# A change to a kernel

A Trainium2 kernel in raw Bass. Each change is traced through the code before it is run; then its result is given, and at the end why.

## The inputs

From the reference program:

~~~python
kernel_name = 'mk_adj_preln_d4_adj_r2_87f797'
~~~

The reference program's inputs, by name, type and shape:

~~~text
x: float32 [4096, 256]
adj: float32 [4096, 4096]
L0_gnn_weightr: float32 [256, 256]
L0_gnn_weightd: float32 [256, 256]
L0_gnn_bias: float32 [256]
L1_gnn_W1: float32 [512, 256]
L1_gnn_W2: float32 [512, 256]
L2_gnn_W: float32 [256, 256]
L2_gnn_b: float32 [256]
L3_gnn_W: float32 [256, 256]
L3_gnn_a: float32 [512, 1]
L3_gnn_wtrans: float32 [512, 256]
~~~

## The kernel

This version passes the check below. Parts that the changes do not touch are left out, as marked.

~~~python
import concourse.bass as bass
from concourse import mybir
from contextlib import ExitStack
P = 128
def gnn_stack(nc, x_in, adj_t, adj, w_gcn, b_gcn, w_conv1, w_conv2, w_gcn2, b_gcn2,
              w_att_t, a_att, w_trans, out):
    f32, f16, bf16, u8, i32 = (mybir.dt.float32, mybir.dt.float16, mybir.dt.bfloat16,
                               mybir.dt.uint8, mybir.dt.int32)
    ALU, ACT, AX = mybir.AluOpType, mybir.ActivationFunctionType, mybir.AxisListType
    N, F = x_in.shape
    NT = N // P
    CH = 512
    NC = N // CH
    TPC = CH // P
    FB = F // P
    PANELS = 2
    GROUPS = NT // PANELS
    STAGES = 4
# ... lines 19 to 25 stand in the diff
    EVACS = [2, 2, 2, 1]
    KB = [4, 4, 4, 2]
    EARLY = 5
# ... lines 29 to 35 left out
    with ctx:
        def sb(name, shape, dt):
            return ctx.enter_context(nc.sbuf_tensor(name, shape, dt))
        def sem(name):
            return ctx.enter_context(nc.semaphore(name))
        Y_WORDS = NT * 2 * YW
        big = sb("big", [P, Y_WORDS + NT * CH], f32)
        feat = sb("feat", [P, NT * F], f32)
        work = sb("work", [P, 10240], f32)
        def words(t, lo, n):
            return t[:, lo:lo + n]
# ... lines 47 to 55 left out
        w_sb = words(work, 8192, 1024).rearrange("p (k f) -> p k f", k=4)
        wa_rows = words(work, 8192 + 2 * F, 2 * F).rearrange("p (s f) -> p s f", s=2)
        bias_row = words(work, 9216, F)
        y_tmp = words(work, 9216 + F, F)
        hs32 = words(work, 9216 + 2 * F, 2 * F).rearrange("p (s f) -> p s f", s=2)
        piece = words(work, 0, NQ * PANELS * CH).rearrange("p (q j n) -> p q j n", q=NQ, j=PANELS)
        piece16 = words(work, 8192, PANELS * CH).bitcast(bf16).rearrange("p (s j n) -> p s j n", s=2, j=PANELS)
# ... lines 63 to 72 stand in the diff
        junk = words(feat, 6144, HALF // 4).bitcast(u8)
        mean_y = words(feat, 6656, F)
# ... lines 75 to 82 stand in the diff
        rz = att_cols[:, 208:216].rearrange("p (s t) -> p s t", s=2)
        zeros16 = sb("zeros16", [P, P], f16)
        ident16 = sb("ident16", [P, P], f16)
        ident32 = sb("ident32", [P, P], f32)
        first_half2 = sb("first_half2", [P, FB, CH], f32)
# ... lines 88 to 95 left out
        uv_sb = sb("uv_sb", [P, NT, 2], f32)
# ... lines 97 to 108 left out
        ps = ctx.enter_context(nc.psum_tensor("ps", [P, 8, 512], f32))
        def out_slot(t):
            return ps[:, 6 + t // 2, (t % 2) * F:(t % 2 + 1) * F]
        piece_in = [sem(f"piece_in{q}") for q in range(NQ)]
        small_in, weights_in = sem("small_in"), sem("weights_in")
        x_in_s = [sem(f"x_in{s}") for s in range(2)]
        parts_in = [sem(f"parts_in{c}") for c in range(NC)]
        x_out = [sem(f"x_out{s}") for s in range(2)]
        h_out = [sem(f"h_out{s}") for s in range(2)]
        memset_done, consts_ready = sem("memset_done"), sem("consts_ready")
        cast8_done, cast16_done = sem("cast8_done"), sem("cast16_done")
        diag_done = sem("diag_done")
        blk_staged, blk_used, half_saved = sem("blk_staged"), sem("blk_used"), sem("half_saved")
        deg_used, deg_done = sem("deg_used"), sem("deg_done")
        lncol_ready, h0_done = sem("lncol_ready"), sem("h0_done")
        var_ready, std_ready = sem("var_ready"), sem("std_ready")
        wa_ps_ready, wa_ready = sem("wa_ps_ready"), sem("wa_ready")
        wa_rows_ps, wa_rows_ready = sem("wa_rows_ps"), sem("wa_rows_ready")
        dve_step = sem("dve_step")
        scaled_ready, hi_split, split_done = sem("scaled_ready"), sem("hi_split"), sem("split_done")
        panel_ready, group_done = sem("panel_ready"), sem("group_done")
        ht1_ready, evac_done, out_ready = sem("ht1_ready"), sem("evac_done"), sem("out_ready")
        out_used = [sem(f"out_used{l}") for l in range(4)]
        hs_ready, hi_ready, post_done = sem("hs_ready"), sem("hi_ready"), sem("post_done")
        gown_ready, gall_ready = sem("gown_ready"), sem("gall_ready")
        ht_ready, ht_evac, ht_summed = sem("ht_ready"), sem("ht_evac"), sem("ht_summed")
# ... lines 135 to 145 stand in the diff
        last_in, last_out = sem("last_in"), sem("last_out")
        x3_in, fin_ready, fin_out = sem("x3_in"), sem("fin_ready"), sem("fin_out")
        def wait(eng, s, v):
            if not isinstance(v, int) or v > 0:
                eng.wait_ge(s, v)
# ... lines 151 to 154 left out
        def staged(l):
            return l * LG - AHEAD_GROUPS
# ... lines 157 to 161 left out
        H = NC // 2
# ... lines 163 to 181 left out
        def _(sp):
# ... lines 183 to 185 left out
            def load_x(src, c, s):
                sp.dma_start(x_ring[:, s, :, :], chunk_rows(src, c)).then_inc(x_in_s[s], 16)
            def load_weights(l):
                src = [w_gcn, w_conv1, w_conv2, w_gcn2][l]
                sp.dma_start(w_sb[:, 0:KB[l], :], src.rearrange("(k p) f -> p k f", p=P)).then_inc(weights_in, 16)
                if l in (0, 3):
                    sp.dma_start(bias_row, (b_gcn if l == 0 else b_gcn2).partition_broadcast(P)).then_inc(weights_in, 16)
# ... lines 193 to 196 left out
            sp.dma_start(w3t_sb[:, :, :], w_att_t.rearrange("(k p) f -> p k f", p=P)).then_inc(small_in, 16)
            sp.dma_start(a_sb[:, :, :], a_att.rearrange("(k p) f -> p k f", p=P)).then_inc(small_in, 16)
            def pieces(c, first=0):
                for g in range(first, GROUPS):
                    sp.wait_ge(cast8_done, c * GROUPS + (g - NQ + 1))
                    sp.wait_ge(cast16_done, c * GROUPS + (g - NQ + 1))
                    load_piece(c, g)
            pieces(0, NQ)
            with sp.Fori(0, H - 1) as r:
                for s in range(2):
                    pieces(2 * r + s + 1)
                    sp.wait_ge(h0_done, (2 * r + s + 1) * TPC)
                    load_x(x_in, 2 * r + s + 2, s)
            pieces(NC - 1)
            for s in range(2):
                sp.wait_ge(h0_done, (NC - 1 + s) * TPC)
                load_x(x_in, s, s)
            sp.wait_ge(deg_done, NC)
            load_weights(0)
            def reload(l, c):
                sp.wait_ge(group_done, staged(l) + (NC - 1) * GROUPS + (c + 1) * TPC // PANELS)
                sp.wait_ge(h_out[c % 2], 16 * (l * H + c // 2 + 1))
                sp.dma_start(feat32[:, c * TPC:(c + 1) * TPC, :], chunk_rows(hs, c)).then_inc(parts_in[c], 16)
            for l in range(4):
                nxt = {0: None, 1: (2, xs), 2: (3, xs), 3: None}[l]
                def store(c, s):
                    sp.wait_ge(post_done, l * NC + c + 1)
                    if l != 1:
                        sp.dma_start(chunk_rows(xs, c), x_ring[:, s, :, :]).then_inc(x_out[s], 16)
                    sp.dma_start(chunk_rows(hs, c), g_ring[:, s, :, :]).then_inc(h_out[s], 16)
                def refill(c, s, cc):
                    sp.wait_ge(x_out[s], 16 * (X_STORES[l] * H + cc + 1))
                    load_x(x_in if l == 0 else xs, c + 2, s)
                with sp.Fori(0, H - 1) as r:
                    for s in range(2):
                        store(2 * r + s, s)
                        if l != 1:
                            refill(2 * r + s, s, r)
                for c in range(4):
                    reload(l, c)
# ... lines 237 to 241 left out
                if l != 1:
                    for s in range(2):
                        sp.wait_ge(x_out[s], 16 * (X_STORES[l] + 1) * H)
# ... lines 245 to 247 left out
                sp.wait_ge(out_ready, (l + 1) * NT)
                if l < 3:
                    load_weights(l + 1)
            sp.wait_ge(uv_ready, 1)
            for s in range(2):
                sp.dma_start(wt_sb[:, :, s * F:(s + 1) * F],
# ... lines 254 to 289 stand in the diff
            att_loads(NC - 2, False, True)
            for s in range(2):
                sp.wait_ge(x_out[s], 16 * 3 * H)
                sp.wait_ge(h_out[s], 16 * 4 * H)
        @block.gpsimd
        def _(pool):
# ... lines 296 to 305 left out
            pool.wait_ge(panel_ready, staged(4))
            nc.gpsimd.memset(Yb[:, :, :, F:YW], 1.0).then_inc(ones_set, 1)
        @block.scalar
        def _(act):
            def copy(out_, in_, **kw):
                return nc.scalar.activation(out_, in_, ACT.Copy, **kw)
# ... lines 312 to 314 left out
            def first_tile(c, t):
# ... lines 316 to 318 left out
                wait(act, split_done, j - 1)
                nc.scalar.activation(hs32[:, t % 2, :], x_ring[:, c % 2, t, :], ACT.Relu,
                                     bias=shift_c[:, t:t + 1], scale=scale_c[:, t:t + 1]).then_inc(h0_done, 1)
                act.wait_ge(h0_done, j + 1)
                copy(parts[:, j, 0, :], hs32[:, t % 2, :]).then_inc(hi_split, 1)
            values, roots = load_cols[:, 0, :, :], load_cols[:, 1, :, :]
            for c in range(NC):
                for g in range(GROUPS):
                    n = c * GROUPS + g
                    act.wait_ge(piece_in[g % NQ], (n // NQ + 1) * 16)
                    wait(act, deg_used, n - 1)
                    copy(piece16[:, g % 2, :, :], piece[:, g % NQ, :, :]).then_inc(cast16_done, 1)
# ... lines 331 to 334 left out
                    if c == 0 and g == GROUPS - 1:
                        act.wait_ge(wa_ps_ready, 1)
                        copy(wa_sb[:, :, :], ps[:, 3, 0:2 * FB].rearrange("p (k s) -> p k s", s=2)).then_inc(wa_ready, 1)
                    if c == H + 1 and g == 3:
                        act.wait_ge(blk_used, blocks_before(H))
                        copy(first_half1, ps[:, 4:6, :]).then_inc(half_saved, 1)
                    if c == H + 1 and g == 6:
                        copy(first_half2[:, :, :], ps[:, 2:4, :]).then_inc(half_saved, 1)
# ... lines 343 to 345 left out
            def split_hi(j):
                act.wait_ge(scaled_ready, j + 1)
                copy(parts[:, j, 0, :], hs32[:, j % 2, :]).then_inc(hi_split, 1)
            def ht_copy(c):
                if c == 0:
                    act.wait_ge(panel_ready, staged(4))
                act.wait_ge(ht_ready, c + 1)
                k = 2 * (c % 2)
                copy(T_all[:, c, :, :], ps[:, k:k + 2, :]).then_inc(ht_evac, 1)
            act.wait_ge(diag_done, NT)
            for l in range(4):
                def stage_groups(c, lo, hi, l=l):
                    if lo == 0 and l in (1, 3):
                        act.wait_ge(diag_done, c + (NT + 1 if l == 1 else NT + NC + 1))
                    for g in range(lo, hi):
                        n = c * GROUPS + (staged(l) + g)
                        wait(act, group_done, n - (STAGES - 1))
                        copy(stage[:, g % STAGES, :, :],
                             adj8[:, g * PANELS:(g + 1) * PANELS, bass.ts(c, CH)]).then_inc(panel_ready, 1)
                def evac(c, e, s):
# ... lines 366 to 383 left out
                    copy(T_sb[:, 2 * e:2 * e + 2, :], ps[:, bank:bank + 2, :]).then_inc(evac_done, 1)
# ... lines 385 to 387 left out
                def post(c, s, cc, tiles):
                    if tiles[0] == 0:
                        wait(act, h_out[s], cc * 16 + 16 * H * l)
# ... lines 391 to 452 left out
                else:
                    chunk(0, 0, None, staged=7)
                if l > 0:
                    chunk(1, 1, 0)
                    chunk(2, 0, 0)
                with act.Fori(2 if l == 0 else 1, H - 1) as r:
                    chunk(r * 2 + 1, 1, r)
                    chunk(r * 2 + 2, 0, r)
                chunk(NC - 1, 1, H - 1, last=True)
                if l in (0, 2):
                    stage_groups(0, 0, 4, l + 1)
# ... lines 464 to 468 left out
                if l == 2:
                    act.wait_ge(wa_rows_ps, 1)
                    copy(wa_rows, ps[:, 4, :].rearrange("p (s f) -> p s f", s=2)).then_inc(wa_rows_ready, 1)
# ... lines 472 to 480 left out
            for c in range(NC):
                act.wait_ge(vb_ps_ready, c + 1)
                copy(t_row[:, c * CH:(c + 1) * CH], ps[:, 6 + c % 2, :]).then_inc(vb_evac, 1)
            for c in range(EARLY, NC):
                ht_copy(c)
            def rows_copy(s, n):
# ... lines 487 to 496 stand in the diff
                act.wait_ge(y_ps_ready, j + 1)
                copy(Yb[:, j, :, 0:F], ps[:, 2 + j % 2, :].rearrange("p (s f) -> p s f", s=2),
                     scale=1.0 / SC).then_inc(y_evac, 1)
            def averages(c, s):
                act.wait_ge(rz_ready, c * 2 + (s + 1))
                if s == 0:
                    wait(act, fin_out, c * 16)
                else:
                    wait(act, fin_ready, c)
                for t in range(TPC):
                    nc.scalar.activation(R[:, s, t, :], ps[:, 4 * s + t, 0:F], ACT.Copy, scale=rz[:, s, t:t + 1])\
                      .then_inc(att_evac, 1)
            def elu_exp(c):
                D, M = R[:, 0, :, :], R[:, 1, :, :]
                act.wait_ge(elu_in, c + 1)
                nc.scalar.activation(M, D, ACT.Relu, scale=-1.0).then_inc(neg_ready, 1)
                nc.scalar.activation(D, D, ACT.Relu)
                act.wait_ge(neg_ready, c + 1)
                nc.scalar.activation(M, M, ACT.Exp, scale=-1.0).then_inc(elu_out, 1)
            def store_result(c):
                act.wait_ge(fin_ready, c + 1)
# ... lines 518 to 550 stand in the diff
            with act.Fori(1, NC - 1) as c:
                att_chunk(c, False, False)
            att_chunk(NC - 1, False, True)
            for t in range(TPC):
                D, M = R[:, 0, t, :], R[:, 1, t, :]
                act.wait_ge(last_in, t + 1)
                nc.scalar.activation(M, D, ACT.Relu, scale=-1.0).then_inc(neg_ready, 1)
                nc.scalar.activation(D, D, ACT.Relu)
                act.wait_ge(neg_ready, NC + t)
                nc.scalar.activation(M, M, ACT.Exp, scale=-1.0).then_inc(last_out, 1)
            store_result(NC - 1)
            act.wait_ge(fin_out, 16 * NC)
        @block.vector
        def _(dve):
            steps = [0]
            class Chain:
                def __init__(self, turn, per_turn):
                    self.turn, self.per_turn, self.k = turn, per_turn, 0
                def link(self, ins):
                    self.k += 1
                    ins.then_inc(dve_step, 1)
                    dve.wait_ge(dve_step, self.turn * self.per_turn + (steps[0] + self.k))
                def end(self, turns):
                    assert self.k == self.per_turn or turns == 1
                    steps[0] += self.k * turns
            def mean_and_variance(t, link):
                link(nc.vector.bn_aggr(mv[:, t, :], stat[:, t, :]))
            def last_variance(link):
# ... lines 579 to 581 left out
                nc.vector.tensor_scalar(var_e[:, t:TPC], var_c[:, t:TPC], EPS, None, ALU.add).then_inc(var_ready, 1)
# ... lines 583 to 601 left out
            def norm_columns(c):
                of = slice(c * TPC, (c + 1) * TPC)
                left = one_over_root(c + 1, values, roots, inverses, ch.link)
                wait(dve, h0_done, c * TPC)
# ... lines 606 to 618 left out
            def stage_block(n, block, k):
# ... lines 620 to 622 left out
                wait(dve, blk_used, n - 1)
# ... lines 624 to 676 left out
            for l in range(4):
# ... lines 678 to 695 left out
                def post(c, s, cc, ch):
# ... lines 697 to 703 left out
                    dve.wait_ge(x_in_s[s], cc * 16 + 16 * (X_USES[l] * H + 1))
                    for t in range(TPC):
# ... lines 706 to 709 left out
                        else:
                            nc.vector.scalar_tensor_tensor(y_t, o_t, dsc[:, bass.ds(i0 + t, 1)], bias_row,
                                                           ALU.mult, ALU.add).then_inc(out_used[l], 1)
# ... lines 713 to 728 left out
                    def scaled(t):
                        wait(dve, hi_ready, i0 + (HI_BASE[l] + t - 1))
                        nc.vector.tensor_scalar(hs32[:, t % 2, :], x_ring[:, s, t, :], scale_c[:, t:t + 1],
                                                shift_c[:, t:t + 1], ALU.mult, ALU.add).then_inc(hs_ready, 1)
                    scaled(0)
                    for t in range(TPC):
# ... lines 735 to 737 left out
                        lo = nc.vector.scalar_tensor_tensor(h_ring[:, s, t, 1, :], hs32[:, t % 2, :], 0.0,
# ... lines 739 to 741 left out
                        else:
                            lo.then_inc(post_done, 1)
# ... lines 744 to 748 left out
                    if l != 3:
                        if not (l == 0 and isinstance(c, int) and c < AHEAD_CHUNKS):
                            dve.wait_ge(panel_ready, c * GROUPS + (staged(l) + GROUPS))
                        dve.wait_ge(diag_done, NT if l == 0 else NT + NC)
                        dve.wait_ge(blk_used, AHEAD_GROUPS)
                        for t in range(TPC):
                            ins = on_diagonal(i0 + t, ALU.subtract if l == 0 else ALU.add)
                        ins.then_inc(diag_done, 1)
                if l == 2:
                    PER += 2
                ch = Chain(0, PER)
                for s in range(2):
                    post(s, s, 0, ch)
                ch.end(1)
                with dve.Fori(0, H - 1) as r:
                    ch = Chain(r, PER)
                    for s in range(2):
                        post(r * 2 + (2 + s), s, r + 1, ch)
                ch.end(H - 1)
            ch = Chain(0, 0)
            nc.vector.tensor_scalar(uv_sb[:, :, :], uv_sb[:, :, :], 1.0 / SC, None, ALU.mult).then_inc(uv_ready, 1)
            dve.wait_ge(uv_ready, 1)
            for c in range(NC):
                dve.wait_ge(vb_evac, c + 1)
                nc.vector.tensor_reduce(vext[:, 0, c:c + 1], t_row[:, c * CH:(c + 1) * CH], AX.X, ALU.max)
# ... lines 774 to 785 left out
            ch.link(nc.vector.tensor_scalar(t_row, t_row, v_c1, v_r, ALU.subtract, ALU.mult))
            for c in range(NC):
                dve.wait_ge(ht_evac, c + 1)
                nc.vector.tensor_reduce(hsum[:, :, c:c + 1], T_all[:, c, :, :], AX.X, ALU.add).then_inc(ht_summed, 1)
            dve.wait_ge(ht_summed, NC)
# ... lines 791 to 801 stand in the diff
                    nc.vector.tensor_tensor_reduce(out=junk, in0=rows[:, h, :], in1=t_row[:, h * HALF:(h + 1) * HALF],
                                                   scale=1.0, scalar=0.0, op0=ALU.mult, op1=ALU.max,
                                                   accum_out=tmx[:, t, h:h + 1]).then_inc(row_used, 1)
                else:
                    nc.vector.tensor_tensor_reduce(out=junk, in0=rows[:, h, :], in1=t_row[:, h * HALF:(h + 1) * HALF],
                                                   scale=1.0, scalar=-1.0, op0=ALU.subtract, op1=ALU.max,
# ... lines 808 to 814 stand in the diff
                nc.vector.tensor_tensor(vM, tmx[:, :, 0:1].rearrange("p t a -> p a t"),
                                        tmx[:, :, 1:2].rearrange("p t a -> p a t"), ALU.max)
                ch.link(nc.vector.tensor_tensor(vm, tmn[:, :, 0:1].rearrange("p t a -> p a t"),
                                                tmn[:, :, 1:2].rearrange("p t a -> p a t"), ALU.max))
                nc.vector.tensor_scalar(vM, vM, v_R, v_c1, ALU.mult, ALU.add)
# ... lines 820 to 833 stand in the diff
                                                ALU.add))
                if s == 1:
                    ch.link(nc.vector.tensor_scalar(z, z, -1.0, None, ALU.mult))
                nc.vector.reciprocal(z, z).then_inc(rz_ready, 1)
            def summed(c, ch):
                D, M = R[:, 0, :, :], R[:, 1, :, :]
                dve.wait_ge(att_evac, c * 2 * TPC + 2 * TPC)
                ch.link(nc.vector.tensor_tensor(D, D, M, ALU.add))
                for t in range(TPC):
                    ins = nc.vector.scalar_tensor_tensor(R[:, 0, t, :], mean_y, lone[:, bass.ds(c * TPC + t, 1)],
                                                         R[:, 0, t, :], ALU.mult, ALU.add)
                ins.then_inc(elu_in, 1)
            def with_residual(c, ch):
                D, M = R[:, 0, :, :], R[:, 1, :, :]
                dve.wait_ge(x3_in, c * 16 + 16)
                dve.wait_ge(elu_out, c + 1)
# ... lines 850 to 906 stand in the diff
                    wait(dve, row_used, 4 * t + 2 * h)
                    extreme(t, h, 0)
                    dve.wait_ge(row_used, 4 * t + 2 * h + 1)
                    extreme(t, h, 1)
            ch = Chain(0, 0)
            shifts(0, ch)
            dve.wait_ge(my_ps_ready, 1)
            ch.link(nc.vector.tensor_scalar(mean_y, ps[:, 5, 0:F], 1.0 / (SC * N), None, ALU.mult))
            nc.vector.scalar_tensor_tensor(mean_y, ps[:, 5, F:2 * F], -1.0 / (SC * N), mean_y, ALU.mult, ALU.add)\
              .then_inc(my_ready, 1)
# ... lines 917 to 923 stand in the diff
            att_chunk(NC - 2, ch, False, False)
            ch.end(1)
            ch = Chain(0, 0)
            att_chunk(NC - 1, ch, False, True)
            dve.wait_ge(x3_in, 16 * NC)
            nc.vector.tensor_scalar(x3, x3, -1.0, None, ALU.add)
# ... lines 930 to 932 left out
            for t in range(TPC):
                i, D = NT - TPC + t, R[:, 0, t, :]
                ch.link(nc.vector.scalar_tensor_tensor(D, ps[:, 4 + t, 0:F], rz[:, 1, t:t + 1], D, ALU.mult, ALU.add))
                nc.vector.scalar_tensor_tensor(D, mean_y, lone[:, i:i + 1], D, ALU.mult, ALU.add).then_inc(last_in, 1)
# ... lines 937 to 944 left out
        def _(pe):
            mm = nc.tensor.matmul
# ... lines 947 to 993 left out
            for l in range(4):
# ... lines 995 to 1064 left out
                if l == 3:
                    pe.wait_ge(wa_ready, 1)
                    for k in range(2):
                        for f in range(FB):
                            ins = spread(ps[:, 4, k * F + f * P:k * F + (f + 1) * P], wa_sb[:, f, k:k + 1])
                    ins.then_inc(wa_rows_ps, 1)
                if l == 0:
                    chunk_after_load()
                else:
                    chunk(0, 0, True, None)
                    pe.wait_ge(weights_in, W_NEEDED[l])
                    chunk(1, 1, False, True)
                    chunk(2, 0, False, False)
                with pe.Fori(1, H - 1) as r:
                    chunk(r * 2 + 1, 1, False, False)
                    chunk(r * 2 + 2, 0, False, False)
                chunk(NC - 1, 1, False, False)
                project(NC - 1, False)
            def transposed(c):
                pe.wait_ge(parts_in[c], 64)
# ... lines 1085 to 1093 left out
            def projected(j):
# ... lines 1095 to 1100 left out
                ins.then_inc(y_ps_ready, 1)
            def spread_rows(s, c):
                pe.wait_ge(cc_ready, c + 1)
                if not (isinstance(c, int) and c == 0):
                    pe.wait_ge(att_evac, c * 2 * TPC + TPC * (s - 1))
                for q in range(2):
                    for t in range(TPC):
# ... lines 1108 to 1125 stand in the diff
            for c in range(NC):
                if c >= 2:
                    pe.wait_ge(vb_evac, c - 1)
                for t in range(TPC):
                    ins = spread(ps[:, 6 + c % 2, t * P:(t + 1) * P], uv_sb[:, c * TPC + t, 1:2])
# ... lines 1131 to 1135 left out
            for j in range(NT):
# ... lines 1137 to 1139 left out
                if j == NT // 2:
                    pe.wait_ge(hsum_ready, 1)
                    for k in range(FB):
                        ins = mm(ps[:, 5, :], hsum1[:, k:k + 1].to_broadcast([P, P]), wt_sb[:, k, :],
                                 start=(k == 0), stop=(k == FB - 1), skip_group_check=True)
                    ins.then_inc(my_ps_ready, 1)
                projected(j)
            pe.wait_ge(out_used[3], NT)
            pe.wait_ge(ones_set, 1)
            pe.wait_ge(y_evac, NT)
            att_chunk(0, False)
            with pe.Fori(1, NC - 1) as c:
                att_chunk(c, False)
            att_chunk(NC - 1, True)
def kernel(x, adj, L0_gnn_weightr, L0_gnn_weightd, L0_gnn_bias, L1_gnn_W1, L1_gnn_W2, L2_gnn_W, L2_gnn_b,
           L3_gnn_W, L3_gnn_a, L3_gnn_wtrans):
    import numpy as np
    import concourse.bacc as bacc
# ... lines 1158 to 1181 left out
~~~

## The check

Each version is built for the chip and then run in the instruction-level simulator with its race detector on. The run must end, and the outputs must be finite and agree with the reference within bounds. A version can fail by a data race, a semaphore race, a deadlock, NaN or inf, wrong values, a read of memory that it has not written, or a refusal by the build. The simulator fills memory that was never written with NaN and refuses most reads of bytes that still belong to an earlier tile. The race detector takes semaphore waits and drains, with what follows from them, as order. Queue order serves between TensorE's matmuls and transposes, except in the row-tile case below; on another engine it does not order a compute instruction's write after an earlier compute instruction's read, whatever the distance. It also counts as data races, when nothing orders them, two engines on one PSUM bank and 32-partition quadrant, reads included; two matmuls from different row tiles of one tiling mode into one bank and quadrant; and two Pool instructions in which different Q7 cores both read or both write the same 16 partitions, the cores being counted from each operand's start partition. A wait on an engine's compute instruction covers its earlier compute instructions. Most reads of SBUF or PSUM bytes last written under another tensor's name are refused, padding included.

## Change 1, to the kernel above

~~~diff
--- before.py
+++ after.py
@@ -19,7 +19,10 @@
     NQ = 4
     HALF = N // 2
     YW = F + 1
-    RING = 8
+    QD = 4
+    QPH = NT // QD
+    QPC = 2 * QPH
+    ALPHA = 0.2
     EPS = 1e-5
     SC = 2048.0
     BIG = 3e38
@@ -63,10 +66,13 @@
         stage0 = words(work, 4096, PANELS * CH).bitcast(bf16).rearrange("p (s j n) -> p s j n", s=2, j=PANELS)
         first_half1 = words(work, 4096 + PANELS * CH, FB * CH).rearrange("p (k n) -> p k n", k=FB)
         Yb = words(big, 0, Y_WORDS).rearrange("p (j s f) -> p j s f", j=NT, s=2)
-        mask = words(big, Y_WORDS, NT * CH).rearrange("p (j n) -> p j n", j=NT)
+        mask = words(big, Y_WORDS, NT * CH // 2).bitcast(bf16).rearrange("p (j n) -> p j n", j=NT)
+        mask_f = words(big, Y_WORDS + NT * CH // 2, 2 * TPC * CH).rearrange("p (s t n) -> p s t n", s=2, t=TPC)
         wt_sb = words(work, 8192, 1024).rearrange("p (k f) -> p k f", k=FB)
         t_row = words(work, 0, 4096)
-        E = words(work, 4096, RING * CH).rearrange("p (s n) -> p s n", s=RING)
+        quads = [words(t, lo, QD * CH).rearrange("p (s n) -> p s n", s=QD)
+                 for t, lo in ((work, 4096), (work, 4096 + QD * CH), (big, Y_WORDS + 12288), (big, Y_WORDS + 14336))]
+        RING = len(quads)
         R = words(work, 8192, 2 * TPC * F).rearrange("p (s t f) -> p s t f", s=2, t=TPC)
         rows = words(feat, 0, 2 * HALF).rearrange("p (s n) -> p s n", s=2)
         AB = words(feat, 4096, WQ * CH).rearrange("p (q n) -> p q n", q=WQ)
@@ -75,8 +81,7 @@
         x3 = words(feat, 6912, TPC * F).rearrange("p (t f) -> p t f", t=TPC)
         att_cols = words(feat, 7936, 256)
         u_col = att_cols[:, 0:NT]
-        v_8 = att_cols[:, NT:3 * NT].rearrange("p (s j) -> p s j", s=2)
-        v_2 = att_cols[:, 3 * NT:5 * NT].rearrange("p (s j) -> p s j", s=2)
+        v_col = att_cols[:, NT:2 * NT]
         tmx = att_cols[:, 160:168].rearrange("p (t h) -> p t h", h=2)
         tmn = att_cols[:, 168:176].rearrange("p (t h) -> p t h", h=2)
         ccol = att_cols[:, 176:176 + 32].rearrange("p (q t) -> p q t", t=TPC)
@@ -135,11 +140,11 @@
         y_ps_ready, y_evac, uv_ready, cols_ready = sem("y_ps_ready"), sem("y_evac"), sem("uv_ready"), sem("cols_ready")
         hsum_ready, my_ps_ready, my_ready = sem("hsum_ready"), sem("my_ps_ready"), sem("my_ready")
         vb_ps_ready, vb_evac, ones_set = sem("vb_ps_ready"), sem("vb_evac"), sem("ones_set")
-        mask_in = [sem(f"mask_in{g}") for g in range(NC)]
+        mask_in = [sem(f"mask_in{s}") for s in range(2)]
         row_in = [sem(f"row_in{h}") for h in range(2)]
         row_used = sem("row_used")
         cc_ready, ab_ps_ready, ab_ready = sem("cc_ready"), sem("ab_ps_ready"), sem("ab_ready")
-        mask_ready, edge_ready = sem("mask_ready"), sem("edge_ready")
+        mask_ready, edge_ready, shifted = sem("mask_ready"), sem("edge_ready"), sem("shifted")
         lin_ready, p_ready, p_used = sem("lin_ready"), sem("p_ready"), sem("p_used")
         rz_ready, att_evac = sem("rz_ready"), sem("att_evac")
         elu_in, elu_out, neg_ready = sem("elu_in"), sem("elu_out"), sem("neg_ready")
@@ -254,36 +259,48 @@
                              w_trans[s * F:(s + 1) * F, :].rearrange("(k p) f -> p k f", p=P)).then_inc(weights_in, 16)
             def load_mask(c, g):
                 src = adj_t.rearrange("(g t p) (c n) -> g c p t n", p=P, t=TPC, n=CH)
-                sp.dma_start(mask[:, g * TPC:(g + 1) * TPC, :], src[g, c, :, :, :]).then_inc(mask_in[g], 16)
+                sp.dma_start(mask_f[:, g % 2, :, :], src[g, c, :, :, :]).then_inc(mask_in[g % 2], 16)
             def load_row(i, h):
                 sp.dma_start(rows[:, h, :], adj.rearrange("(i p) (h n) -> i h p n", p=P, h=2)[i, h, :, :])\
                   .then_inc(row_in[h], 16)
-            sp.wait_ge(panel_ready, staged(4))
-            for g in range(NC // 2):
-                load_mask(0, g)
             sp.wait_ge(ht_ready, NC)
             for h in range(2):
                 load_row(0, h)
             def next_row(i, h):
                 sp.wait_ge(row_used, (i - 1) * 4 + 2 * h + 2)
                 load_row(i, h)
-            for i in range(1, TPC + 1):
+            def next_mask(c, g):
+                sp.wait_ge(mask_ready, c * NC + g - 1)
+                load_mask(c, g)
+            for i in range(1, TPC):
                 for h in range(2):
                     next_row(i, h)
-            sp.wait_ge(y_ps_ready, NT)
-            for g in range(NC // 2, NC):
-                load_mask(0, g)
+                if i == 2:
+                    sp.wait_ge(y_ps_ready, NT // 2)
+                    sp.wait_ge(ht_summed, NC // 2)
+                    for g in range(2):
+                        load_mask(0, g)
+            for h in range(2):
+                next_row(TPC, h)
+            for g in range(2, 4):
+                next_mask(0, g)
             def att_loads(c, first, last):
-                for t in range(1 if first else 2, TPC):
-                    for h in range(2):
-                        next_row((c + 1) * TPC + t, h)
-                rows_after = {} if last else {0: (0, 0), 2: (0, 1), 5: (1, 0), 6: (1, 1)}
-                for g in range(NC):
-                    sp.wait_ge(lin_ready, c * NT + (NT + (g + 1) * TPC) // 2)
-                    load_mask(c + 1, g)
+                if first:
+                    later = [(0, 4), (0, 5), (0, 6), (0, 7), (1, 0), (1, 1)]
+                    for n, (cc, g) in enumerate(later):
+                        next_row(TPC + 1 + n // 2, n % 2)
+                        next_mask(cc, g)
+                else:
+                    for n in range(4):
+                        if n < 2:
+                            next_mask(c + 1, n)
+                        next_row((c + 1) * TPC + 2 + n // 2, n % 2)
+                rows_after = {} if last else {2: (0, 0), 3: (0, 1), 4: (1, 0), 6: (1, 1)}
+                for g in range(2, NC):
                     if g in rows_after:
                         t, h = rows_after[g]
                         next_row((c + 2) * TPC + t, h)
+                    next_mask(c + 1, g)
             att_loads(0, True, False)
             with sp.Fori(1, NC - 2) as c:
                 att_loads(c, False, False)
@@ -487,10 +504,10 @@
                 act.wait_ge(ab_ps_ready, n)
                 copy(AB[:, 2 * s:2 * s + 2, :], ps[:, 4 * s:4 * s + 2, :]).then_inc(ab_ready, 1)
             def mask_exponents(c, g):
-                act.wait_ge(mask_in[g], c * 16 + 16)
-                m = mask[:, g * TPC:(g + 1) * TPC, :]
-                copy(m, m, scale=BIG, bias=-BIG).then_inc(mask_ready, 1)
-            mask_exponents(0, 0)
+                act.wait_ge(mask_in[g % 2], (c * (NC // 2) + (g // 2 + 1)) * 16)
+                copy(mask[:, g * TPC:(g + 1) * TPC, :], mask_f[:, g % 2, :, :], scale=BIG, bias=-BIG)                    .then_inc(mask_ready, 1)
+            for g in range(2):
+                mask_exponents(0, g)
             for j in range(NT):
                 if j == ROWS_AT:
                     rows_copy(0, 1)
@@ -518,33 +535,49 @@
                 act.dma_start(chunk_rows(out, c), R[:, 0, :, :]).then_inc(fin_out, 16)
             def load_x3(c):
                 act.dma_start(x3, chunk_rows(xs, c)).then_inc(x3_in, 16)
+            def scores(c, k):
+                s, q = k // QPH, k % QPH
+                slots = quads[k % RING]
+                if q == 0:
+                    act.wait_ge(ab_ready, c * 2 + s + 1)
+                if not (isinstance(c, int) and c == 0 and k < RING):
+                    act.wait_ge(p_used, c * QPC + (k - RING + 1))
+                for t in range(QD):
+                    j = q * QD + t
+                    ins = nc.scalar.activation(slots[:, t, :], AB[:, 2 * s, :], ACT.Prelu, bias=v_col[:, j:j + 1],
+                                               alpha=ALPHA)
+                ins.then_inc(edge_ready, 1)
             def att_chunk(c, first, last):
-                for s in range(2):
-                    for j in range(NT):
-                        if j % 2 == 0:
-                            act.wait_ge(lin_ready, c * NT + (s * NT + j) // 2 + 1)
-                        nc.scalar.activation(E[:, j % RING, :], E[:, j % RING, :], ACT.Exp, bias=v_2[:, s, j:j + 1])\
-                          .then_inc(p_ready, 1)
-                        if s == 0 and j % TPC == 0 and j // TPC + 1 < NC:
-                            mask_exponents(c, j // TPC + 1)
-                        if s == 1 and j == NT - 1 and not last:
-                            mask_exponents(c + 1, 0)
-                        if s == 0:
-                            if j == 9 and not first:
-                                averages(c - 1, 1)
-                            if j == 14:
-                                wait(act, lin_ready, c * NT)
-                                rows_copy(1, c * 2 + 2)
-                            if j == 22 and not first:
-                                elu_exp(c - 1)
-                            if j == 28 and not first:
-                                store_result(c - 1)
-                                load_x3(c)
-                        else:
-                            if j == 9:
-                                averages(c, 0)
-                            if j == 24 and not last:
-                                rows_copy(0, c * 2 + 3)
+                for k in range(QPC):
+                    act.wait_ge(lin_ready, c * QPC + k + 1)
+                    slots = quads[k % RING]
+                    nc.scalar.activation(slots, slots, ACT.Exp, scale=1.0 if k < QPH else -1.0).then_inc(p_ready, 1)
+                    if k == 3 and not first:
+                        averages(c - 1, 1)
+                    if k == 6:
+                        wait(act, lin_ready, c * QPC)
+                        rows_copy(1, c * 2 + 2)
+                    if k == QPH + 3:
+                        averages(c, 0)
+                    if k == QPC - 2 and not last:
+                        rows_copy(0, c * 2 + 3)
+                    if k + 2 < QPC:
+                        scores(c, k + 2)
+                    elif not last:
+                        scores(c + 1, k + 2 - QPC)
+                    if first and k + 2 < QPH:
+                        mask_exponents(c, k + 2)
+                    if not first and k < 2:
+                        mask_exponents(c, k + QPH - 2)
+                    if not last and QPH + 2 <= k:
+                        mask_exponents(c + 1, k - QPH - 2)
+                    if k == 6 and not first:
+                        elu_exp(c - 1)
+                    if k == QPH and not first:
+                        store_result(c - 1)
+                        load_x3(c)
+            for k in range(2):
+                scores(0, k)
             act.wait_ge(cols_ready, 1)
             load_x3(0)
             att_chunk(0, True, False)
@@ -791,11 +824,7 @@
             nc.vector.tensor_reduce(hsum1[:, :], hsum[:, :, :], AX.X, ALU.add).then_inc(hsum_ready, 1)
             dve.wait_ge(ht_ready, NC)
             nc.vector.tensor_copy(u_col, uv_sb[:, :, 0])
-            for s in range(2):
-                sign = 1.0 - 2.0 * s
-                nc.vector.tensor_scalar(v_8[:, s, :], uv_sb[:, :, 1], 0.8 * sign, None, ALU.mult)
-                ins = nc.vector.tensor_scalar(v_2[:, s, :], uv_sb[:, :, 1], 0.2 * sign, None, ALU.mult)
-            ins.then_inc(cols_ready, 1)
+            nc.vector.tensor_copy(v_col, uv_sb[:, :, 1]).then_inc(cols_ready, 1)
             ch.end(1)
             def extreme(t, h, low):
                 if not low:
@@ -808,7 +837,7 @@
                                                    accum_out=tmn[:, t, h:h + 1]).then_inc(row_used, 1)
             def shifts(c, ch):
                 vM, vm, s_p, s_n, l_p, l_n = (ccol[:, 4:5, :], ccol[:, 5:6, :], ccol[:, 4:5, :], ccol[:, 5:6, :],
-                                              ccol[:, 6:7, :], ccol[:, 7:8, :])
+                                              ccol[:, 1:2, :], ccol[:, 3:4, :])
                 u = u_col[:, bass.ds(c * TPC, TPC)].rearrange("p (a t) -> p a t", a=1)
                 dve.wait_ge(row_used, c * 4 * TPC + 4 * TPC)
                 dve.wait_ge(ab_ps_ready, c * 2) if not (isinstance(c, int) and c == 0) else None
@@ -820,14 +849,12 @@
                 ch.link(nc.vector.tensor_scalar(vm, vm, v_nR, v_c2, ALU.mult, ALU.add))
                 nc.vector.tensor_tensor(s_p, vM, u, ALU.add)
                 ch.link(nc.vector.tensor_tensor(s_n, vm, u, ALU.add))
-                nc.vector.scalar_tensor_tensor(l_p, s_p, 0.2, s_p, ALU.mult, ALU.max)
-                ch.link(nc.vector.scalar_tensor_tensor(l_n, s_n, 0.2, s_n, ALU.mult, ALU.max))
-                nc.vector.tensor_tensor(ccol[:, 0:1, :], u, l_p, ALU.subtract)
-                nc.vector.scalar_tensor_tensor(ccol[:, 1:2, :], u, 0.2, l_p, ALU.mult, ALU.subtract)
-                nc.vector.tensor_tensor(ccol[:, 2:3, :], l_n, u, ALU.subtract)
-                nc.vector.scalar_tensor_tensor(ccol[:, 3:4, :], u, -0.2, l_n, ALU.mult, ALU.add).then_inc(cc_ready, 1)
+                nc.vector.scalar_tensor_tensor(l_p, s_p, ALPHA, s_p, ALU.mult, ALU.max)
+                nc.vector.tensor_copy(ccol[:, 0:1, :], u)
+                nc.vector.tensor_copy(ccol[:, 2:3, :], u)
+                nc.vector.scalar_tensor_tensor(l_n, s_n, ALPHA, s_n, ALU.mult, ALU.max).then_inc(cc_ready, 1)
             def reciprocals(c, s, ch):
-                dve.wait_ge(p_used, c * 2 * NT + (s + 1) * NT)
+                dve.wait_ge(p_used, c * QPC + (s + 1) * QPH)
                 z = rz[:, s, :].rearrange("p (t a) -> p t a", a=1)
                 ch.link(nc.vector.tensor_tensor(z, ps[:, 4 * s:4 * s + 4, F:YW],
                                                 lone[:, bass.ds(c * TPC, TPC)].rearrange("p (t a) -> p t a", a=1),
@@ -850,57 +877,46 @@
                 ch.link(nc.vector.scalar_tensor_tensor(D, x3, -1.0, D, ALU.add, ALU.add))
                 nc.vector.tensor_tensor(D, D, M, ALU.add).then_inc(fin_ready, 1)
             SEARCHES = 4 * TPC
-            SHIFT = 23
-            AHEAD = (NT - SHIFT) // 2
-            def searches(c, first):
-                if first:
-                    plan = {m * (SHIFT - 1) // (SEARCHES - 1): (c + 1, m) for m in range(SEARCHES)}
-                else:
-                    plan = {2 * (m - AHEAD): (c + 1, m) for m in range(AHEAD, SEARCHES)}
-                if not (isinstance(c, int) and c == NC - 2):
-                    plan.update({SHIFT + 1 + 2 * m: (c + 2, m) for m in range(AHEAD)})
-                return plan
+            SHIFT = 11
+            AHEAD = QPC - SHIFT
+            def searches(c, k, first, last):
+                if last:
+                    return []
+                if k >= SHIFT:
+                    return [] if isinstance(c, int) and c == NC - 2 else [(c + 2, k - SHIFT)]
+                if first and k < AHEAD:
+                    return [(c + 1, 2 * k), (c + 1, 2 * k + 1)]
+                return [(c + 1, AHEAD + k)]
             def att_chunk(c, ch, first, last):
-                plan = {} if last else searches(c, first)
-                for s in range(2):
-                    edge = ALU.max if s == 0 else ALU.min
-                    dve.wait_ge(ab_ready, c * 2 + (s + 1))
-                    for pair in range(NT // 2 + 1):
-                        n = s * (NT // 2) + pair
-                        c_m, m = plan.get(n, (0, None)) if pair < NT // 2 else (0, None)
-                        if m is not None:
-                            dve.wait_ge(row_used, c_m * SEARCHES + m)
-                            if m % 2 == 0:
-                                dve.wait_ge(row_in[m // 2 % 2], (c_m * TPC + m // 4) * 16 + 16)
-                        if pair == 4:
-                            if s == 1:
-                                reciprocals(c, 0, ch)
-                            elif not first:
-                                reciprocals(c - 1, 1, ch)
-                        if pair == 8 and s == 0 and not first:
-                            summed(c - 1, ch)
-                        if pair == 13 and s == 0 and not first:
-                            with_residual(c - 1, ch)
-                        if n == SHIFT and pair < NT // 2 and not last:
-                            shifts(c + 1, ch)
-                        if pair < NT // 2:
-                            for j in (2 * pair, 2 * pair + 1):
-                                k = s * NT + j
-                                if not (first and k < RING):
-                                    dve.wait_ge(p_used, c * 2 * NT + (k - RING + 1))
-                                ins = nc.vector.scalar_tensor_tensor(E[:, j % RING, :], AB[:, 2 * s, :],
-                                                                     v_8[:, s, j:j + 1], AB[:, 2 * s + 1, :],
-                                                                     ALU.add, edge)
-                            ins.then_inc(edge_ready, 1)
-                        if pair >= 1:
-                            i = 2 * (pair - 1)
-                            if s == 0 and i % TPC == 0:
-                                dve.wait_ge(mask_ready, c * NC + (i // TPC + 1))
-                            dve.wait_ge(edge_ready, c * NT + (s * NT // 2 + pair))
-                            slots = E[:, i % RING:i % RING + 2, :]
-                            nc.vector.tensor_tensor(slots, mask[:, i:i + 2, :], slots, ALU.add).then_inc(lin_ready, 1)
-                        if m is not None:
-                            extreme(m // 4, m // 2 % 2, m % 2)
+                for k in range(QPC):
+                    s, q = k // QPH, k % QPH
+                    slots = quads[k % RING]
+                    if k == SHIFT and not last:
+                        shifts(c + 1, ch)
+                    if q == 0:
+                        dve.wait_ge(ab_ready, c * 2 + (s + 1))
+                    found = searches(c, k, first, last)
+                    for c_m, m in found:
+                        if m % 2 == 0:
+                            dve.wait_ge(row_in[m // 2 % 2], (c_m * TPC + m // 4) * 16 + 16)
+                    dve.wait_ge(edge_ready, c * QPC + k + 1)
+                    nc.vector.tensor_tensor(slots, slots, AB[:, 2 * s + 1:2 * s + 2, :].to_broadcast([P, QD, CH]),
+                                            ALU.subtract).then_inc(shifted, 1)
+                    for c_m, m in found:
+                        extreme(m // 4, m // 2 % 2, m % 2)
+                    if k == 3 and not first:
+                        reciprocals(c - 1, 1, ch)
+                    if k == QPH + 3:
+                        reciprocals(c, 0, ch)
+                    if k == 5 and not first:
+                        summed(c - 1, ch)
+                    if k == QPH and not first:
+                        with_residual(c - 1, ch)
+                    if s == 0:
+                        dve.wait_ge(mask_ready, c * NC + (q + 1))
+                    dve.wait_ge(shifted, c * QPC + k + 1)
+                    nc.vector.tensor_tensor(slots, slots, mask[:, q * QD:(q + 1) * QD, :],
+                                            ALU.add if s == 0 else ALU.subtract).then_inc(lin_ready, 1)
             for t in range(TPC):
                 for h in range(2):
                     dve.wait_ge(row_in[h], t * 16 + 16)
@@ -917,7 +933,7 @@
             att_chunk(0, ch, True, False)
             ch.end(1)
             with dve.Fori(1, NC - 2) as c:
-                ch = Chain(c - 1, 8 + 1)
+                ch = Chain(c - 1, 8)
                 att_chunk(c, ch, False, False)
             ch.end(NC - 3)
             ch = Chain(0, 0)
@@ -1108,18 +1124,21 @@
                         ins = spread(ps[:, 4 * s + q, t * P:(t + 1) * P], ccol[:, 2 * s + q, t:t + 1])
                 ins.then_inc(ab_ps_ready, 1)
             def att_chunk(c, last):
-                for s in range(2):
-                    pe.wait_ge(ab_ready, c * 2 + (s + 1))
-                    for j in range(NT):
-                        pe.wait_ge(p_ready, c * 2 * NT + (s * NT + j + 1))
+                for k in range(QPC):
+                    s, q = k // QPH, k % QPH
+                    if q == 0:
+                        pe.wait_ge(ab_ready, c * 2 + (s + 1))
+                    if k == 4:
+                        spread_rows(1, c)
+                    if k == QPH + 4 and not last:
+                        spread_rows(0, c + 1)
+                    pe.wait_ge(p_ready, c * QPC + k + 1)
+                    for jj in range(QD):
+                        j = q * QD + jj
                         for t in range(TPC):
-                            ins = mm(ps[:, 4 * s + t, 0:YW], E[:, j % RING, t * P:(t + 1) * P], Yb[:, j, s, :],
+                            ins = mm(ps[:, 4 * s + t, 0:YW], quads[k % RING][:, jj, t * P:(t + 1) * P], Yb[:, j, s, :],
                                      start=(j == 0), stop=(j == NT - 1), skip_group_check=True)
-                        ins.then_inc(p_used, 1)
-                        if s == 0 and j == 10:
-                            spread_rows(1, c)
-                        if s == 1 and j == 16 and not last:
-                            spread_rows(0, c + 1)
+                    ins.then_inc(p_used, 1)
             for c in range(EARLY):
                 transposed(c)
             pe.wait_ge(uv_ready, 1)
~~~

### Trace

1. The diff in order.
 - Constants: RING=8 goes; QD=4 and ALPHA=0.2 arrive. With N=4096 (t_row) and F=256: NT=32, NC=8, QPH=8, QPC=16.
 - Buffers: `mask` becomes bf16, `mask_f` is an f32 ring of two, and E becomes four `quads`. `v_col` replaces `v_8`/`v_2`.
 - Semaphores: two `mask_in`, a new `shifted`.
 - SP: new mask and row load order.
 - ACT: mask conversion out of place, `scores` (Prelu), Exp per quad.
 - DVE: column copies, `shifts`, `reciprocals` count, search plan, subtract and mask passes, Chain 9 to 8.
 - PE: `att_chunk` by quad, spreads at k=4 and k=12.

2. Space. From Y_WORDS: mask is 0..8192 words, mask_f 8192..12288, quads 2 and 3 12288..16384. That equals the NT*CH=16384 words allocated. Quads 0 and 1 take work 4096..8192, the old E. Closed.

3. Are mask_f and quads 2 and 3 free? The definition of T_all is left out. The old code loaded masks 4..7 (words 8192 up) only after `y_ps_ready, NT`, which fits T_all there at 1024 words per chunk. mask_f would cover chunks 0..3, and the load waits `y_ps_ready, NT // 2` and `ht_summed, NC // 2`. Quads 2 and 3 are first written by scores(0,2), after ACT's y loop and a lin_ready wait, which follows all DVE sums. The printed lines agree.

4. Does scores(0,0) read v_col too early? It comes before `act.wait_ge(cols_ready, 1)`. It waits ab_ready 1, whose copy waited ab_ps_ready 1, for which PE waited cc_ready 1. DVE issues that increment after the v_col copy. Closed by `pe.wait_ge(cc_ready, c + 1)`.

5. Arithmetic. s=0: exp(prelu(u+v) - l_p + mask). s=1: exp(-(prelu - l_n - mask)). Rows 0 and 2 hold u, rows 1 and 3 the shifts. The mask is 0 or -3e38, finite in bf16, so masked terms give exp of a huge negative value, 0. Values agree with the old formula.

6. Chain. `shifts` links vm, vm, s_n: 3. reciprocals(c-1,1) links 2, reciprocals(c,0) 1, summed 1, with_residual 1. The total is 8, matching `Chain(c - 1, 8)`. l_p and l_n read s_p and s_n after the s_n link.

7. Ring. scores(c,k) reuses slot k%4 after p_used c*16+k-3. For c=0, k=4 that is 1, so PE has finished quad 0. Middle: c=3, k=9 waits 54. Last: c=7, k=15 waits 124. Exp waits lin_ready, PE waits p_ready, and the mask pass waits `shifted`. Slot ordering closes.

8. AB and PSUM. PE spreads s=1 into banks 4 and 5 at k=4 after att_evac 8c, made by ACT at k=3. ACT copies at k=6, before scores(c,8). For c+1, PE spreads at k=12 after att_evac 8c+4 (ACT k=11) and cc_ready c+2 (DVE k=11); ACT copies at k=14. For c=0, bank 5 was read by DVE for mean_y; PE has waited p_ready 4, which follows lin_ready 4, issued after mean_y. No bank overlap and no cycle.

9. Mask supply. Chunk 0 converts g=2..7 at k=0..5. Then (c+1,0..5) go at k=10..15 and (c+1,6..7) at the next k=0,1. Mask g of c+1 overwrites after lin_ready of quad 8+g, its last reader. next_mask waits mask_ready c*8+g-1, so two loads never share a slot or an open semaphore count.

10. Row supply in chunk 0. next_row(5,0) waits row_used 18, made at k=0; mask(0,4) waits mask_ready 3, made at ACT k=0. Row(7,1) needs 28, made at k=6; row(8,0) needs 30, made at k=8. DVE wants row 8 at k=11. The steady chunk shifts the same pattern. One item stays open: SP now waits y_ps_ready 16 before loading row 3, and `rows_copy(0, 1)` at ROWS_AT needs row 3 searched. ROWS_AT is left out, so no finding rests on it.

11. Searches. Chunk 0 gives m=(2k,2k+1) for k<5, then 10..15 at k=5..10: all 16. k=11..15 take m=0..4 of c+2 and the next chunk takes 5..15. The counts are right.

12. What went with the old searches? The old loop had `dve.wait_ge(row_used, c_m * SEARCHES + m)` before each extreme, and the initial loop still has `dve.wait_ge(row_used, 4 * t + 2 * h + 1)` between its two. Every extreme writes the same `junk` in full (`out=junk`); the accumulator columns differ. The new code waits only on row_in, before both, then runs `for c_m, m in found: extreme(...)`. Is the second junk write ordered after the first? At c=0, k=0, found is [(1,0),(1,1)]. extreme(0,0,0) and extreme(0,0,1) are adjacent on DVE with nothing between them.

13. Does a wait elsewhere cover junk in later turns? Take c=2, k=6. Since extreme at k=5, DVE waits `shifted` for quad 5 (the subtract before that extreme), then edge_ready for quad 6. Scores quad 6 was issued in ACT's k=4 turn, after lin_ready of quad 4, which covers only the extreme at k=4. The last row_in wait, at k=5 (m=10), stands before that extreme. So the k=5 extreme is uncovered there as well. In chunk 0 the pair has no wait at all.

14. Is DVE queue order enough? The check gives queue order only to TensorE. For VectorE the Trainium skill, "VectorE: DVE Perf Modes", warns that the DRAIN is no visibility fence for dependent instructions; it does not speak of write after write. The stated order is semaphore waits and drains, so two full-width writes of junk stand unordered. junk's values are never read, so the numbers would not suffer.

15. Weighing. The junk writes are met first, in chunk 0 at k=0, on every schedule. The possible SP cycle over ROWS_AT cannot be decided from the printed lines. All other handoffs close. The forecast is a data race on `junk` between consecutive searches; the remaining doubt is whether same-engine write after write is counted.

Verdict before the run: it fails with a data race (chance of passing: 23 in 100).

### Result

The version deadlocked.

~~~text
DeadlockException: Deadlock detected!
simulate(): machine quiescent with 52 timeline(s) still parked — deadlock:
  core 0 I-14249: parked on SemWait { wait: SyncWait { sync_type: semaphore, id: 160, ant_name: Some("y_evac"), wait_mode: sem_ge_imm, wait_value: Some(1), wait_reg: None }, receive_overhead_ns: 29 }
  core 0 I-15298: parked on SemWait { wait: SyncWait { sync_type: semaphore, id: 96, ant_name: Some("barrier_Pool_Activation_PE_DVE_SP_gather"), wait_mode: sem_ge_imm, wait_value: Some(4), wait_reg: None }, receive_overhead_ns: 8 }
  core 0 I-3435: parked on SemWait { wait: SyncWait { sync_type: semaphore, id: 169, ant_name: Some("mask_in0"), wait_mode: sem_ge_imm, wait_value: Some(16), wait_reg: None }, receive_overhead_ns: 8 }
[cut]
~~~

## Trying a fix

The printed part of the message, which is cut, parks one timeline at `y_evac` 1 and another at `mask_in0` 16. ACT calls `mask_exponents(0, g)` before its y loop, so it waits for the first mask load. SP holds that load at `sp.wait_ge(y_ps_ready, NT // 2)`, count 16. PE stops early in `projected`, likely at j=2, since `y_evac` comes only from ACT's loop. The cycle was set off by the new SP wait with the conversions left ahead of the loop. The wait protects T_all, so the conversions move behind the loop. The same wait also holds back row 3, which `rows_copy(0, 1)` needs; loading row 3 first removes any dependence on ROWS_AT. Step 12's missing `row_used` wait returns as well.

~~~diff
--- before.py
+++ after.py
@@ -276,5 +276,5 @@
                 for h in range(2):
                     next_row(i, h)
-                if i == 2:
+                if i == TPC - 1:
                     sp.wait_ge(y_ps_ready, NT // 2)
                     sp.wait_ge(ht_summed, NC // 2)
@@ -507,6 +507,4 @@
                 act.wait_ge(mask_in[g % 2], (c * (NC // 2) + (g // 2 + 1)) * 16)
                 copy(mask[:, g * TPC:(g + 1) * TPC, :], mask_f[:, g % 2, :, :], scale=BIG, bias=-BIG)                    .then_inc(mask_ready, 1)
-            for g in range(2):
-                mask_exponents(0, g)
             for j in range(NT):
                 if j == ROWS_AT:
@@ -577,4 +575,6 @@
                         store_result(c - 1)
                         load_x3(c)
+            for g in range(2):
+                mask_exponents(0, g)
             for k in range(2):
                 scores(0, k)
@@ -904,4 +904,5 @@
                                             ALU.subtract).then_inc(shifted, 1)
                     for c_m, m in found:
+                        dve.wait_ge(row_used, c_m * SEARCHES + m)
                         extreme(m // 4, m // 2 % 2, m % 2)
                     if k == 3 and not first:
~~~

ACT can now serve all 32 projections, so `y_ps_ready` reaches 16 and both masks load before ACT waits for them. Rows 0 to 3 load without any projection count. The restored `row_used` wait equals the number of earlier searches, 16 at the first one of chunk 0, so DVE cannot block itself. What remains is a race that the deadlock hid, most likely over T_all, whose definition is left out, or in the new quad handoffs. Chance of passing: 80 in 100.

The patched version stopped with an error in the simulator.

~~~text
NotImplementedError: the simulator doesn't model ACTIVATE function Prelu
~~~

### A second try, on top of the first

The first try's deadlock is gone: the error names ACTIVATE function Prelu, which `scores` issues only after the y loop and the moved mask conversions. A second fault now shows: the simulator has no Prelu, and `ACT.Prelu` is the line that change 1 added. A repair needs the same values from Relu, Exp and VectorE. With x = u+v, prelu(x) = relu(0.8x) + 0.2u + 0.2v. Relu takes scale 0.8 and a column of 0.8v; the subtracted row becomes l_p - 0.2u, or l_n - 0.2u; 0.2v enters as the Exp bias, negated for s=1. That bias differs per tile, so Exp runs four times per quad, with one `p_ready` at the end. The new rows read l_p and l_n, so `shifts` needs one more link, and the chain returns to 9.

~~~diff
--- before.py
+++ after.py
@@ -83,4 +83,5 @@
         u_col = att_cols[:, 0:NT]
         v_col = att_cols[:, NT:2 * NT]
+        v_2 = att_cols[:, 2 * NT:4 * NT].rearrange("p (s j) -> p s j", s=2)
         tmx = att_cols[:, 160:168].rearrange("p (t h) -> p t h", h=2)
         tmn = att_cols[:, 168:176].rearrange("p (t h) -> p t h", h=2)
@@ -543,6 +544,6 @@
                 for t in range(QD):
                     j = q * QD + t
-                    ins = nc.scalar.activation(slots[:, t, :], AB[:, 2 * s, :], ACT.Prelu, bias=v_col[:, j:j + 1],
-                                               alpha=ALPHA)
+                    ins = nc.scalar.activation(slots[:, t, :], AB[:, 2 * s, :], ACT.Relu, bias=v_col[:, j:j + 1],
+                                               scale=1.0 - ALPHA)
                 ins.then_inc(edge_ready, 1)
             def att_chunk(c, first, last):
@@ -550,5 +551,10 @@
                     act.wait_ge(lin_ready, c * QPC + k + 1)
                     slots = quads[k % RING]
-                    nc.scalar.activation(slots, slots, ACT.Exp, scale=1.0 if k < QPH else -1.0).then_inc(p_ready, 1)
+                    for t in range(QD):
+                        j = (k % QPH) * QD + t
+                        ins = nc.scalar.activation(slots[:, t, :], slots[:, t, :], ACT.Exp,
+                                                   bias=v_2[:, k // QPH, j:j + 1],
+                                                   scale=1.0 if k < QPH else -1.0)
+                    ins.then_inc(p_ready, 1)
                     if k == 3 and not first:
                         averages(c - 1, 1)
@@ -825,5 +831,8 @@
             dve.wait_ge(ht_ready, NC)
             nc.vector.tensor_copy(u_col, uv_sb[:, :, 0])
-            nc.vector.tensor_copy(v_col, uv_sb[:, :, 1]).then_inc(cols_ready, 1)
+            nc.vector.tensor_scalar(v_col, uv_sb[:, :, 1], 1.0 - ALPHA, None, ALU.mult)
+            for s in range(2):
+                ins = nc.vector.tensor_scalar(v_2[:, s, :], uv_sb[:, :, 1], ALPHA * (1.0 - 2.0 * s), None, ALU.mult)
+            ins.then_inc(cols_ready, 1)
             ch.end(1)
             def extreme(t, h, low):
@@ -838,5 +847,5 @@
             def shifts(c, ch):
                 vM, vm, s_p, s_n, l_p, l_n = (ccol[:, 4:5, :], ccol[:, 5:6, :], ccol[:, 4:5, :], ccol[:, 5:6, :],
-                                              ccol[:, 1:2, :], ccol[:, 3:4, :])
+                                              ccol[:, 6:7, :], ccol[:, 7:8, :])
                 u = u_col[:, bass.ds(c * TPC, TPC)].rearrange("p (a t) -> p a t", a=1)
                 dve.wait_ge(row_used, c * 4 * TPC + 4 * TPC)
@@ -853,5 +862,7 @@
                 nc.vector.tensor_copy(ccol[:, 0:1, :], u)
                 nc.vector.tensor_copy(ccol[:, 2:3, :], u)
-                nc.vector.scalar_tensor_tensor(l_n, s_n, ALPHA, s_n, ALU.mult, ALU.max).then_inc(cc_ready, 1)
+                ch.link(nc.vector.scalar_tensor_tensor(l_n, s_n, ALPHA, s_n, ALU.mult, ALU.max))
+                nc.vector.scalar_tensor_tensor(ccol[:, 1:2, :], u, -ALPHA, l_p, ALU.mult, ALU.add)
+                nc.vector.scalar_tensor_tensor(ccol[:, 3:4, :], u, -ALPHA, l_n, ALU.mult, ALU.add).then_inc(cc_ready, 1)
             def reciprocals(c, s, ch):
                 dve.wait_ge(p_used, c * QPC + (s + 1) * QPH)
@@ -935,5 +946,5 @@
             ch.end(1)
             with dve.Fori(1, NC - 2) as c:
-                ch = Chain(c - 1, 8)
+                ch = Chain(c - 1, 9)
                 att_chunk(c, ch, False, False)
             ch.end(NC - 3)
~~~

Relu and Exp with a column bias both ran in the kernel before the change, and the sum of the terms equals the old exponent for both signs. Columns 64 to 128 of `att_cols` are free below `tmx` at 160. The chain counts 4 links in `shifts`, 3 in `reciprocals`, 1 in `summed` and 1 in `with_residual`, which is 9. The risk left is a race in the quad, mask or T_all handoffs, which no run has yet reached. Chance of passing: 80 in 100.

The patched version passed the check.

The patched version passed; it was not run on a chip. The deadlock is cured. "which no run has yet reached" is false for the first two mask loads, which are part of the T_all handoff as step 3 reads it, and for their conversions: ACT makes those before the first Prelu. That the wait "protects T_all" is a guess at left-out lines. The row 3 move and the `row_used` wait had no run alone, and whether row 3 had to move rests on `ROWS_AT`, which is left out. Given up are Prelu and one Exp per quad; VectorE could have added 0.2v instead.

## Why change 1 failed

An in-order engine cannot wait for a load gated on its own later work; the rule follows from the code. Before the change, the first masks waited for `panel_ready, staged(4)` and not for `y_ps_ready`, so ACT's early conversion was safe. A chip would hang too: the Trainium skill ("Debugging Trainium Hangs") names unsatisfiable waits as a hang cause. The second fault is the simulator's limit: a function it does not model stops the run, which says nothing of a chip. The second try only goes round that limit.

The trace in hindsight. Step 9 went wrong. It began the mask supply at "Chunk 0 converts g=2..7 at k=0..5" and never ran g=0 and 1, though the diff prints `mask_exponents(0, g)` directly above `for j in range(NT):`. Step 3 quoted the gate `y_ps_ready, NT // 2` and used it only as proof that the buffer was free; step 10 met it again and looked only at ROWS_AT. "All other handoffs close" in step 15 was therefore false. Step 5 checked Prelu's arithmetic and did not ask whether the simulator models the function.

Step 13's example also fails: at c=2, k=5, `summed(c - 1, ch)` links after `extreme`, and that wait covers it. k=6 followed by k=7 would be the better case. The adjacent pair of step 12, at c=0, k=0, does have no wait between the two `junk` writes. It is not met first, since ACT never reaches the first scores. Whether it would be reported was not run: the patched version has `dve.wait_ge(row_used, c_m * SEARCHES + m)` before each `extreme`.

To carry over. When a change moves a load behind a later semaphore, find the first consumer's wait in its engine's program order and check that the gate can reach its value without anything that engine issues after that wait.
